# Bank layout of the key and value projections in the linear self-attention of a decoder-layer kernel, with their semaphore counts

A Trainium2 kernel in raw Bass, reviewed for correctness before it was run.

## The reference

~~~python
import numpy as np
import jax
import jax.numpy as jnp
def _softmax(x, axis=-1):
    return jax.nn.softmax(x, axis=axis)
def _gelu(x):
    return jax.nn.gelu(x, approximate=True)
def _silu(x):
    return jax.nn.silu(x)
def _sigmoid(x):
    return jax.nn.sigmoid(x)
def _layernorm(x, axis=-1, eps=1e-05):
    m = jnp.mean(x, axis=axis, keepdims=True)
    v = jnp.var(x, axis=axis, keepdims=True)
    return (x - m) / jnp.sqrt(v + eps)
def _scatter_add(tgt, idx, src, axis=0):
    return tgt.at[idx].add(src)
def _segment_sum(src, seg, n):
    return jax.ops.segment_sum(src, seg, n)
kernel_name = 'mk_decoder_postln_d1_seqx_r8_c13286'
def setup_inputs(seed: int=0):
    np.random.seed(seed)
    _w = jnp.asarray
    def _rec_inputs():
        import jax
        import jax.numpy as jnp
        _rk = jax.random.key(seed)
        x = -0.0002928 + 1 * jax.random.normal(jax.random.fold_in(_rk, 1), (16, 128, 128), jnp.float32)
        _lenS = 128 - jax.random.randint(jax.random.fold_in(_rk, 7), (16,), 0, max(1, 128 // 4) + 1, jnp.int32)
        _lenS2 = 128 - jax.random.randint(jax.random.fold_in(_rk, 8), (16,), 0, max(1, 128 // 4) + 1, jnp.int32)
        _ctx_1024P = jax.random.normal(jax.random.fold_in(_rk, 11), (16, 16, 128), jnp.float32)
        _ctx_1024c = jax.random.dirichlet(jax.random.fold_in(_rk, 511), 0.3 * jnp.ones((16,), jnp.float32), (16, 128))
        _ctx_1024t = jnp.einsum('bsk,bkd->bsd', _ctx_1024c, _ctx_1024P)
        _ctx_1024t = _ctx_1024t * jax.lax.rsqrt(jnp.mean(jnp.square(_ctx_1024t)) + 1e-12) * 0.953939
        ctx_1024 = -0.000514642 + 1.00011 * (_ctx_1024t + 0.3 * jax.random.normal(jax.random.fold_in(_rk, 611), (16, 128, 128), jnp.float32))
        return (x, ctx_1024)
    x, ctx_1024 = _rec_inputs()
    def _L0_attn_setup():
        import jax, jax.numpy as jnp
        import numpy as np
        EPS_LN = 1e-06
        STAB = 0.001
        def layer_norm(x, gamma, beta):
            mu = jnp.mean(x, axis=-1, keepdims=True)
            var = jnp.mean(jnp.square(x - mu), axis=-1, keepdims=True)
            return (x - mu) * jax.lax.rsqrt(var + EPS_LN) * gamma + beta
        key = jax.random.key(seed)
        B, L, E, H, F = (8, 256, 128, 16, 512)
        dh = E // H
        ks = jax.random.split(key, 12)
        s_attn = 1.0 / np.sqrt(E)
        s_ffn1 = 1.0 / np.sqrt(E)
        s_ffn2 = 1.0 / np.sqrt(F)
        return {'x': jax.random.normal(ks[0], (B, L, E), jnp.float32), 'gamma1': jnp.ones((E,), jnp.float32), 'beta1': jnp.zeros((E,), jnp.float32), 'wq': jax.random.normal(ks[1], (E, H, dh), jnp.float32) * s_attn, 'wk': jax.random.normal(ks[2], (E, H, dh), jnp.float32) * s_attn, 'wv': jax.random.normal(ks[3], (E, H, dh), jnp.float32) * s_attn, 'wo': jax.random.normal(ks[4], (H, dh, E), jnp.float32) * s_attn, 'w1': jax.random.normal(ks[5], (E, F), jnp.float32) * s_ffn1, 'b1': jnp.zeros((F,), jnp.float32), 'w2': jax.random.normal(ks[6], (F, E), jnp.float32) * s_ffn2, 'b2': jnp.zeros((E,), jnp.float32)}
    _L0_attn_all = _L0_attn_setup()
    _L0_attn_in = {k: v for k, v in _L0_attn_all.items() if k in ('gamma1', 'beta1', 'wq', 'wk', 'wv', 'wo', 'w1', 'b1', 'w2', 'b2')}
    del _L0_attn_all
    def _L0_xattn_setup():
        import jax, jax.numpy as jnp
        import numpy as np
        EPS = 1e-06
        ROPE_THETA = 10000.0
        def _layernorm(x, w, b):
            mu = jnp.mean(x, axis=-1, keepdims=True)
            var = jnp.var(x, axis=-1, keepdims=True)
            return (x - mu) * jax.lax.rsqrt(var + EPS) * w + b
        def _apply_rope(q):
            b, h, s, d = q.shape
            inv_freq = 1.0 / ROPE_THETA ** (jnp.arange(0, d, 2, dtype=jnp.float32) / d)
            ang = jnp.arange(s, dtype=jnp.float32)[:, None] * inv_freq[None, :]
            cos = jnp.cos(ang)[None, None]
            sin = jnp.sin(ang)[None, None]
            qp = q.reshape(b, h, s, d // 2, 2)
            qe, qo = (qp[..., 0], qp[..., 1])
            out = jnp.stack([qe * cos - qo * sin, qe * sin + qo * cos], axis=-1)
            return out.reshape(b, h, s, d)
        key = jax.random.key(seed)
        ks = jax.random.split(key, 8)
        b, s1, s2, qdim, kdim, H = (2, 256, 128, 128, 128, 16)
        hd = qdim // H
        sc = 0.02
        return {'x': jax.random.normal(ks[0], (b, s1, qdim), jnp.float32), 'y': jax.random.normal(ks[1], (b, s2, kdim), jnp.float32), 'q_w': jax.random.normal(ks[2], (qdim, qdim), jnp.float32) * sc, 'q_b': jnp.zeros((qdim,), jnp.float32), 'kv_w': jax.random.normal(ks[3], (2 * qdim, kdim), jnp.float32) * sc, 'kv_b': jnp.zeros((2 * qdim,), jnp.float32), 'qn_w': jnp.ones((hd,), jnp.float32), 'qn_b': jnp.zeros((hd,), jnp.float32), 'kn_w': jnp.ones((hd,), jnp.float32), 'kn_b': jnp.zeros((hd,), jnp.float32), 'out_w': jax.random.normal(ks[4], (qdim, qdim), jnp.float32) * sc, 'out_b': jnp.zeros((qdim,), jnp.float32)}
    _L0_xattn_all = _L0_xattn_setup()
    _L0_xattn_in = {k: v for k, v in _L0_xattn_all.items() if k in ('q_w', 'q_b', 'kv_w', 'kv_b', 'qn_w', 'qn_b', 'kn_w', 'kn_b', 'out_w', 'out_b')}
    del _L0_xattn_all
    def _L0_ffn_setup():
        import jax, jax.numpy as jnp
        import numpy as np
        HIDDEN = 128
        NUM_EXPERTS = 8
        TOP_K = 2
        B, S = (2, 256)
        key = jax.random.key(seed)
        k1, k2, k3, k4, k5 = jax.random.split(key, 5)
        d, dff, E = (HIDDEN, 4 * HIDDEN, NUM_EXPERTS)
        x = jax.random.normal(k1, (B, S, d), dtype=jnp.float32)
        W1 = jax.random.normal(k2, (E, d, dff), dtype=jnp.float32) * (1.0 / np.sqrt(d))
        b1 = jax.random.normal(k3, (E, dff), dtype=jnp.float32) * 0.01
        W2 = jax.random.normal(k4, (E, dff, d), dtype=jnp.float32) * (1.0 / np.sqrt(dff))
        b2 = jax.random.normal(k5, (E, d), dtype=jnp.float32) * 0.01
        return {'x': x, 'W1': W1, 'b1': b1, 'W2': W2, 'b2': b2}
    _L0_ffn_all = _L0_ffn_setup()
    _L0_ffn_in = {k: v for k, v in _L0_ffn_all.items() if k in ('W1', 'b1', 'W2', 'b2')}
    del _L0_ffn_all
    return {'x': x, 'ctx_1024': ctx_1024, 'L0_attn_gamma1': _L0_attn_in['gamma1'], 'L0_attn_beta1': _L0_attn_in['beta1'], 'L0_attn_wq': _L0_attn_in['wq'], 'L0_attn_wk': _L0_attn_in['wk'], 'L0_attn_wv': _L0_attn_in['wv'], 'L0_attn_wo': _L0_attn_in['wo'], 'L0_attn_w1': _L0_attn_in['w1'], 'L0_attn_b1': _L0_attn_in['b1'], 'L0_attn_w2': _L0_attn_in['w2'], 'L0_attn_b2': _L0_attn_in['b2'], 'L0_xattn_q_w': _L0_xattn_in['q_w'], 'L0_xattn_q_b': _L0_xattn_in['q_b'], 'L0_xattn_kv_w': _L0_xattn_in['kv_w'], 'L0_xattn_kv_b': _L0_xattn_in['kv_b'], 'L0_xattn_qn_w': _L0_xattn_in['qn_w'], 'L0_xattn_qn_b': _L0_xattn_in['qn_b'], 'L0_xattn_kn_w': _L0_xattn_in['kn_w'], 'L0_xattn_kn_b': _L0_xattn_in['kn_b'], 'L0_xattn_out_w': _L0_xattn_in['out_w'], 'L0_xattn_out_b': _L0_xattn_in['out_b'], 'L0_ffn_W1': _L0_ffn_in['W1'], 'L0_ffn_b1': _L0_ffn_in['b1'], 'L0_ffn_W2': _L0_ffn_in['W2'], 'L0_ffn_b2': _L0_ffn_in['b2']}
def reference(x, ctx_1024, L0_attn_gamma1, L0_attn_beta1, L0_attn_wq, L0_attn_wk, L0_attn_wv, L0_attn_wo, L0_attn_w1, L0_attn_b1, L0_attn_w2, L0_attn_b2, L0_xattn_q_w, L0_xattn_q_b, L0_xattn_kv_w, L0_xattn_kv_b, L0_xattn_qn_w, L0_xattn_qn_b, L0_xattn_kn_w, L0_xattn_kn_b, L0_xattn_out_w, L0_xattn_out_b, L0_ffn_W1, L0_ffn_b1, L0_ffn_W2, L0_ffn_b2):
    import jax
    import jax.numpy as jnp
    def _L0_attn_ref(x, gamma1, beta1, wq, wk, wv, wo, w1, b1, w2, b2):
        import jax, jax.numpy as jnp
        import numpy as np
        EPS_LN = 1e-06
        STAB = 0.001
        def layer_norm(x, gamma, beta):
            mu = jnp.mean(x, axis=-1, keepdims=True)
            var = jnp.mean(jnp.square(x - mu), axis=-1, keepdims=True)
            return (x - mu) * jax.lax.rsqrt(var + EPS_LN) * gamma + beta
        ln1 = layer_norm(x, gamma1, beta1)
        q = jnp.einsum('ble,ehd->blhd', ln1, wq)
        k = jnp.einsum('ble,ehd->blhd', ln1, wk)
        v = jnp.einsum('ble,ehd->blhd', ln1, wv)
        qp = jax.nn.relu(q) + STAB
        kp = jax.nn.relu(k) + STAB
        kvs = jnp.einsum('blhm,blhd->bhmd', kp, v)
        num = jnp.einsum('blhm,bhmd->blhd', qp, kvs)
        ksum = jnp.sum(kp, axis=1)
        den = jnp.einsum('blhm,bhm->blh', qp, ksum)
        att = num / den[..., None]
        attn_out = jnp.einsum('blhd,hde->ble', att, wo)
        add1 = attn_out + x
        ln2 = layer_norm(add1, gamma1, beta1)
        h = jax.nn.gelu(jnp.einsum('ble,ef->blf', ln2, w1) + b1, approximate=False)
        out2 = jax.nn.gelu(jnp.einsum('blf,fe->ble', h, w2) + b2, approximate=False)
        return out2 + add1
    def _L0_xattn_ref(x, y, q_w, q_b, kv_w, kv_b, qn_w, qn_b, kn_w, kn_b, out_w, out_b):
        import jax, jax.numpy as jnp
        import numpy as np
        EPS = 1e-06
        ROPE_THETA = 10000.0
        def _layernorm(x, w, b):
            mu = jnp.mean(x, axis=-1, keepdims=True)
            var = jnp.var(x, axis=-1, keepdims=True)
            return (x - mu) * jax.lax.rsqrt(var + EPS) * w + b
        def _apply_rope(q):
            b, h, s, d = q.shape
            inv_freq = 1.0 / ROPE_THETA ** (jnp.arange(0, d, 2, dtype=jnp.float32) / d)
            ang = jnp.arange(s, dtype=jnp.float32)[:, None] * inv_freq[None, :]
            cos = jnp.cos(ang)[None, None]
            sin = jnp.sin(ang)[None, None]
            qp = q.reshape(b, h, s, d // 2, 2)
            qe, qo = (qp[..., 0], qp[..., 1])
            out = jnp.stack([qe * cos - qo * sin, qe * sin + qo * cos], axis=-1)
            return out.reshape(b, h, s, d)
        b, s1, c = x.shape
        _, s2, _ = y.shape
        H = 16
        hd = c // H
        scale = hd ** (-0.5)
        q = (x @ q_w.T + q_b).reshape(b, s1, H, hd).transpose(0, 2, 1, 3)
        kv = (y @ kv_w.T + kv_b).reshape(b, s2, 2, H, hd).transpose(2, 0, 3, 1, 4)
        k, v = (kv[0], kv[1])
        q = _layernorm(q, qn_w, qn_b)
        k = _layernorm(k, kn_w, kn_b)
        q = _apply_rope(q) * scale
        attn = jnp.einsum('bhqd,bhkd->bhqk', q, k)
        attn = jax.nn.softmax(attn, axis=-1)
        o = jnp.einsum('bhqk,bhkd->bhqd', attn, v)
        o = o.transpose(0, 2, 1, 3).reshape(b, s1, c)
        return o @ out_w.T + out_b
    def _L0_ffn_ref(x, W1, b1, W2, b2):
        import jax, jax.numpy as jnp
        import numpy as np
        HIDDEN = 128
        NUM_EXPERTS = 8
        TOP_K = 2
        B, S = (2, 256)
        Bm, Sm, d = x.shape
        E = W1.shape[0]
        x_flat = x.reshape(-1, d)
        h = jnp.mod(x_flat[:, :TOP_K].sum(axis=1).astype(jnp.int32), E)
        sel = jnp.stack([h, jnp.mod(h + 1, E)], axis=1)
        def step(acc, params):
            e, W1e, b1e, W2e, b2e = params
            w = jnp.any(sel == e, axis=1).astype(x.dtype) / TOP_K
            y = jnp.maximum(x_flat @ W1e + b1e, 0.0) @ W2e + b2e
            return (acc + w[:, None] * y, None)
        init = jnp.zeros_like(x_flat)
        out_flat, _ = jax.lax.scan(step, init, (jnp.arange(E), W1, b1, W2, b2))
        return out_flat.reshape(Bm, Sm, d)
    x = _layernorm(x + _L0_attn_ref(x, L0_attn_gamma1, L0_attn_beta1, L0_attn_wq, L0_attn_wk, L0_attn_wv, L0_attn_wo, L0_attn_w1, L0_attn_b1, L0_attn_w2, L0_attn_b2), axis=-1)
    x = _layernorm(x + _L0_xattn_ref(x, ctx_1024, L0_xattn_q_w, L0_xattn_q_b, L0_xattn_kv_w, L0_xattn_kv_b, L0_xattn_qn_w, L0_xattn_qn_b, L0_xattn_kn_w, L0_xattn_kn_b, L0_xattn_out_w, L0_xattn_out_b), axis=-1)
    x = _layernorm(x + _L0_ffn_ref(x, L0_ffn_W1, L0_ffn_b1, L0_ffn_W2, L0_ffn_b2), axis=-1)
    return x
_drawn_inputs = setup_inputs
def setup_inputs(seed=0):
    import zlib
    import numpy as np
    out = dict(_drawn_inputs(seed))
    spreads = {'L0_attn_gamma1': (1.0, 0.2),
     'L0_attn_beta1': (0.0, 0.1),
     'L0_attn_b1': (0.0, 0.1),
     'L0_attn_b2': (0.0, 0.1),
     'L0_xattn_q_b': (0.0, 0.529),
     'L0_xattn_kv_b': (0.0, 0.1),
     'L0_xattn_qn_w': (1.0, 0.6),
     'L0_xattn_qn_b': (0.0, 1.527),
     'L0_xattn_kn_w': (1.0, 0.6),
     'L0_xattn_kn_b': (0.0, 2.0),
     'L0_xattn_out_b': (0.0, 0.1)}
    factors = {'L0_ffn_b1': 8.0, 'L0_ffn_b2': 8.0}
    for name, (base, spread) in spreads.items():
        noise = np.random.default_rng([zlib.crc32(name.encode()), seed]).standard_normal(out[name].shape)
        drawn = base * np.exp(spread * noise) if base else spread * noise
        out[name] = jnp.asarray(drawn.astype(out[name].dtype))
    for name, factor in factors.items():
        out[name] = (out[name] * factor).astype(out[name].dtype)
    return out
~~~

## The kernel before

This version failed with a data race:

~~~text
PsumBankConflict: PSUM bank conflict (core 0): Activation READ(ps) and the earlier DVE READ(ps) both use PSUM bank 4, partitions 0-31, and nothing orders them: the earlier instruction is DVE instruction #50 and engine Activation is only synchronized with DVE instructions through #48. Two engines may not access one 2048-byte PSUM bank within the same 32-partition quadrant at the same time, reads included and whether or not their bytes overlap (here partitions 0-127 on DVE and 0-127 on Activation): the bank is one single-ported RAM per partition and the hardware does not arbitrate. On trn2 the NEFF runs to completion and NRT reports TRAINIUM_NC_ERROR_TYPE_PSUM_COLLISION (NRT_EXEC_COMPLETED_WITH_ERR, code 1004), a colliding read can return corrupted data and a colliding Activation or DVE write is mostly dropped; measured for every pairing of a PE write, an Activation read or write and a DVE read or write in one block, clean across quadrants and across banks. Order the two with a semaphore wait, or put them on different banks. (neuron-cc's scheduler fences such pairs, in a pass concourse does not run; Tile serializes the accesses to each PSUM bank.)
[cut]
~~~

Parts that the change does not touch are left out, as marked.

~~~python
from contextlib import ExitStack
import numpy as np
import concourse.bass as bass
from concourse import mybir
F32 = mybir.dt.float32
BF16 = mybir.dt.bfloat16
I32 = mybir.dt.int32
U32 = mybir.dt.uint32
ALU = mybir.AluOpType
ACT = mybir.ActivationFunctionType
AX = mybir.AxisListType
P = 128
B = 16
H = 16
HD = 8
GB = 4
G = B // GB
W = GB * P
NTOK = B * P
NF = 4
NE = 8
SLOTS = B + NE - 1
ROW = P + 4
STAB = 0.001
NO_TOKEN = 65536.0
TERMS_K = (0, 0, 0, 1, 1, 2)
TERMS_Q = (0, 1, 2, 0, 1, 0)
KROWS = HD * len(TERMS_K)
HALF = 64
CONSTS = ("ident", "center", "mean8", "same_head", "rotate", "cos", "sin", "lower", "ones", "row0")
# ... lines 31 to 51 left out
def decoder_layer(nc, x, ctx_in, gamma1, beta1, wq, wk, wv, wo, w1, b1, w2, b2, q_w, q_b, kv_w, kv_b,
                  qn_w, qn_b, kn_w, kn_b, out_w, out_b, eW1, eb1, eW2, eb2, consts, ones_row, out):
    q_scr = nc.dram_tensor("q_parts_scratch", (3, P, NTOK), BF16).ap()
    k_scr = nc.dram_tensor("k_parts_scratch", (3, P, NTOK), BF16).ap()
    sorted_scr = nc.dram_tensor("sorted_scratch", (SLOTS * P, ROW), F32).ap()
    out_rows = out.rearrange("b s e -> (b s) e")
    with ExitStack() as ctx:
        def sb(name, shape, dt=F32):
            return ctx.enter_context(nc.sbuf_tensor(name, shape, dt))
        def sem(name):
            return ctx.enter_context(nc.semaphore(name))
        X = sb("X", [P, NTOK])
        N = sb("N", [P, NTOK])
        LNT = sb("LNT", [P, NTOK])
        QP = sb("QP", [P, NTOK])
        KP = sb("KP", [P, NTOK])
        V = sb("V", [P, NTOK])
        ADD = sb("ADD", [P, NTOK])
        CTX = sb("CTX", [P, NTOK])
        KVS = sb("KVS", [P, B, P + H + 4])
        PART = sb("PART", [P, 2, 3, W], BF16)
        QPK = sb("QPK", [P, H // 2, NTOK], BF16)
        KPK = sb("KPK", [P, H // 2, NTOK], BF16)
        EW1 = sb("EW1", [P, NE, NF * P])
        EW2 = sb("EW2", [P, NE, NF, P])
        VAUG = sb("VAUG", [P, B, H, HD + 1])
        EXPS = CTX[:, :].rearrange("p (r w) -> p r w", r=4)
        qpk_f = QPK[:, :, :].rearrange("p i t -> p (i t)").bitcast(F32)
        kpk_f = KPK[:, :, :].rearrange("p i t -> p (i t)").bitcast(F32)
        HT = qpk_f[:, 0:4096].rearrange("p (r c w) -> p r c w", r=2, c=NF)
        CTXT = qpk_f[:, 4096:6144]
        X2 = KVS[:, :, 0:ROW]
        XS = kpk_f[:, 0:SLOTS * ROW].rearrange("p (s r) -> p s r", s=SLOTS)
        XST = qpk_f[:, 0:SLOTS * P]
        HE = kpk_f[:, SLOTS * ROW:SLOTS * ROW + 2 * NF * P].rearrange("p (c t) -> p c t", c=2 * NF)
        C = sb("C", [P, len(CONSTS) * P + 64])
        K = {n: C[:, i * P:(i + 1) * P] for i, n in enumerate(CONSTS)}
# ... lines 89 to 91 left out
        WQ = sb("WQ", [P, P])
        WKV = sb("WKV", [P, 2 * P])
        WO = sb("WO", [P, P])
        W1 = sb("W1", [P, NF * P])
        W2 = sb("W2", [P, NF, P])
        XW = sb("XW", [P, 4, P])
        XWT = sb("XWT", [P, 4, P])
        cols = sb("cols", [P, 24])
        GAMMA, BETA, QB, KB, QNW, QNB, KNW, KNB, QBC, KBC = (cols[:, i:i + 1] for i in range(10))
# ... lines 101 to 109 left out
        RD = sb("RD", [P, B, H])
        M = sb("M", [P, 2, H])
        NEGM = sb("NEGM", [H, 2, P], BF16)
# ... lines 113 to 115 left out
        OH = V[:, 0:P].rearrange("p (b e) -> p b e", e=NE)
# ... lines 117 to 122 left out
        XBS = ADD[:, 0:P]
        RES = ADD[:, P:3 * P].rearrange("p (a e) -> p a e", a=2)
        OUTN = ADD[:, 3 * P:4 * P]
# ... lines 126 to 129 left out
        ps = ctx.enter_context(nc.psum_tensor("ps", [P, 8, W], F32))
        def cs(g):
            return slice(g * W, (g + 1) * W)
        def blk(t, b):
            return t[:, b * P:(b + 1) * P]
        def rows_of(t, g):
# ... lines 136 to 154 left out
        s_q = sem("s_q"); s_kv = sem("s_kv")
        s_qp = sem("s_qp"); s_kp = sem("s_kp"); s_v = sem("s_v")
        s_kvs = sem("s_kvs"); s_kvsm = sem("s_kvsm")
        s_num = sem("s_num"); s_rd1 = sem("s_rd1"); s_att = sem("s_att")
# ... lines 159 to 198 left out
        def _(sp):
# ... lines 200 to 206 left out
            sp.dma_start(WQ[:, :], wq.rearrange("e h d -> e (h d)")).then_inc(ld_attn, 16)
            sp.dma_start(WKV[:, 0:P], wk.rearrange("e h d -> e (h d)")).then_inc(ld_attn, 16)
            sp.dma_start(WKV[:, P:2 * P], wv.rearrange("e h d -> e (h d)")).then_inc(ld_attn, 16)
            sp.dma_start(WO[:, :], wo.rearrange("h d e -> (h d) e")).then_inc(ld_attn, 16)
            sp.dma_start(W1[:, :], w1).then_inc(ld_attn, 16)
# ... lines 212 to 252 left out
                sp.wait_ge(s_negm, b + 1)
                for par in range(2):
                    r = HALF * par + KROWS
                    sp.dma_start(QPK[r:r + 1, :, b * P:(b + 1) * P],
                                 NEGM[par * 8:par * 8 + 8, b % 2, :]).then_inc(s_mrow[b % 2], 16)
            sp.wait_ge(s_sort, 16 * B)
            sp.wait_ge(s_sc, 4 * B)
            sp.dma_start(XS, sorted_scr.rearrange("(s p) r -> p s r", p=P)).then_inc(s_xs, 16)
        @block.tensor
        def _(pe):
            mm = nc.tensor.matmul
            def transposes(bank, src, g, done, k=GB):
                for j in range(k):
                    last = nc.tensor.transpose(ps[:, bank, j * P:(j + 1) * P], blk(src, g * GB + j), K["ident"])
                last.then_inc(done, 1)
            pe.wait_ge(ld_const, 16)
            pe.wait_ge(ld_xw, 48)
            pe.wait_ge(ld_small, 16 * 12)
            for n, right in enumerate((K["center"], K["center"], K["ident"], K["ident"])):
                mm(ps[:, 7, n * P:(n + 1) * P], XW[:, n, :], right, start=True, stop=True)
            mm(ps[:, 6, 0:1], K["center"], QB, start=True, stop=True)
            mm(ps[:, 6, 1:2], K["center"], KB, start=True, stop=True).then_inc(s_prep, 1)
            def norm_T(n):
                for g in range(G):
                    pe.wait_ge(s_norm[n], g + 1)
                    if g >= 2:
                        pe.wait_ge(s_lnT[n], g - 1)
                    transposes(g % 2, N, g, s_nT[n])
            norm_T(0)
            pe.wait_ge(ld_attn, 16 * 6)
            pe.wait_ge(s_xwt, 2)
            for g in range(G):
                pe.wait_ge(s_lnT[0], g + 1)
                if g >= 2:
                    pe.wait_ge(s_qp, g - 1)
                mm(ps[:, 2 + g % 2, :], WQ[:, :], LNT[:, cs(g)], start=True, stop=True).then_inc(s_q, 1)
                if g >= 2:
                    pe.wait_ge(s_kp, g - 1)
                    pe.wait_ge(s_v, g - 1)
                for j in range(GB):
                    last = mm(ps[:, 4 + 2 * (g % 2) + j // 2, (j % 2) * 2 * P:(j % 2 + 1) * 2 * P],
                              blk(LNT, g * GB + j), WKV[:, :], start=True, stop=True)
                last.then_inc(s_kv, 1)
            for g in range(G):
                pe.wait_ge(s_kp, g + 1)
                pe.wait_ge(s_v, g + 1)
                if g == 0:
                    pe.wait_ge(s_lnT[0], G)
                    pe.wait_ge(s_qp, G)
                if g >= 2:
                    pe.wait_ge(s_kvsm, g - 1)
                for j in range(GB):
                    b = g * GB + j
                    mm(ps[:, g % 2, j * P:(j + 1) * P], blk(KP, b), blk(V, b), start=True, stop=True)
                    last = mm(ps[:, 2 + g % 2, j:j + 1], blk(KP, b), K["ones"][:, 0:1], start=True, stop=True)
                last.then_inc(s_kvs, 1)
            for g in range(G):
                pe.wait_ge(s_kvsm, g + 1)
                if g == 0:
                    pe.wait_ge(s_kp, G)
                    pe.wait_ge(s_v, G)
                if g >= 2:
                    pe.wait_ge(s_att, g - 1)
                for j in range(GB):
                    b = g * GB + j
                    last = mm(ps[:, 4 + 2 * (g % 2) + j // 2, (j % 2) * 2 * P:(j % 2) * 2 * P + P + H],
                              blk(QP, b), KVS[:, b, 0:P + H], start=True, stop=True)
                last.then_inc(s_num, 1)
            for g in range(G):
                pe.wait_ge(s_att, g + 1)
                if g == 0:
                    pe.wait_ge(s_kvsm, G)
                if g >= 2:
                    pe.wait_ge(s_attTs, g - 1)
                transposes(g % 2, KP, g, s_attT)
            for g in range(G):
                pe.wait_ge(s_attTs, g + 1)
                if g >= 2:
                    pe.wait_ge(s_add, g - 1)
                for j in range(GB):
                    last = mm(ps[:, 2 + g % 2, j * P:(j + 1) * P], blk(QP, g * GB + j), WO[:, :], start=True, stop=True)
                last.then_inc(s_ao, 1)
            pe.wait_ge(s_attTs, G)
            norm_T(1)
            def ffn1(g):
                pe.wait_ge(s_lnT[1], g + 1)
                for c in range(NF):
                    if g >= 1:
                        pe.wait_ge(s_g1, NF * (g - 1) + c + 1)
                    mm(ps[:, 4 + c, :], W1[:, c * P:(c + 1) * P], LNT[:, cs(g)], start=True, stop=True).then_inc(s_f1, 1)
            def ffn2(g):
                pe.wait_ge(s_g1, NF * (g + 1))
# ... lines 345 to 348 left out
                for j in range(GB):
                    o = ps[:, 2 + g % 2, j * P:(j + 1) * P]
                    for c in range(NF):
                        mm(o, HT[:, g % 2, c, j * P:(j + 1) * P], W2[:, c, :], start=(c == 0), stop=False)
                    last = mm(o, K["row0"], rows[:, 0, :], start=False, stop=True)
                last.then_inc(s_f2, 1)
            pe.wait_ge(s_att, G)
# ... lines 356 to 366 left out
            for g in range(G):
# ... lines 368 to 370 left out
                if g >= 2:
                    pe.wait_ge(s_n8[0], g - 1)
                    pe.wait_ge(s_sq[0], g - 1)
                mm(ps[:, 2 + g % 2, :], XWT[:, 1, :], CTXT[:, cs(g)], start=True, stop=True).then_inc(s_kc, 1)
                if g == 0:
                    pe.wait_ge(s_g1, NF * G)
                if g >= 2:
                    pe.wait_ge(s_vaug, g - 1)
                for j in range(GB):
                    last = mm(ps[:, 4 + g % 2, j * P:(j + 1) * P], blk(CTXT, g * GB + j), XWT[:, 2, :], start=True, stop=True)
                last.then_inc(s_v2, 1)
                pe.wait_ge(s_sq[0], g + 1)
                if g >= 2:
                    pe.wait_ge(s_lv[0], g - 1)
                mm(ps[:, 6 + g % 2, :], K["mean8"], QP[:, cs(g)], start=True, stop=True).then_inc(s_var[0], 1)
            pe.wait_ge(s_cTs, G)
            norm_T(2)
            for g in range(G):
# ... lines 389 to 391 left out
                if g >= 2:
                    pe.wait_ge(s_n8[1], g - 1)
                mm(ps[:, 2 + g % 2, :], XWT[:, 0, :], LNT[:, cs(g)], start=True, stop=True).then_inc(s_qc, 1)
                pe.wait_ge(s_sq[1], g + 1)
                if g == 0:
                    pe.wait_ge(s_lv[0], G)
                if g >= 2:
                    pe.wait_ge(s_lv[1], g - 1)
                mm(ps[:, 6 + g % 2, :], K["mean8"], QP[:, cs(g)], start=True, stop=True).then_inc(s_var[1], 1)
            for g in range(G):
                pe.wait_ge(s_aff[1], g + 1)
                if g == 0:
                    pe.wait_ge(s_vaug, G)
                if g >= 2:
                    pe.wait_ge(s_t2, g - 1)
                mm(ps[:, 4 + g % 2, :], K["rotate"], V[:, cs(g)], start=True, stop=True).then_inc(s_rot, 1)
            def unit(u):
                b, r = divmod(u, 4)
                return b, r % 2, r // 2
            def scores_for_max(u):
# ... lines 412 to 420 left out
                for j in range(4):
                    last = mm(ps[:, u % 2, j * P:(j + 1) * P], QPK[HALF * par:HALF * par + KROWS, 4 * half + j, t],
                              KPK[HALF * par:HALF * par + KROWS, 4 * half + j, t], start=True, stop=True)
                last.then_inc(s_sm, 1)
            def max_T(b):
# ... lines 426 to 431 left out
            def scores(u):
# ... lines 433 to 442 left out
                for j in range(4):
                    last = mm(ps[:, 2 + u % 3, j * P:(j + 1) * P], KPK[HALF * par:HALF * par + KROWS + 1, 4 * half + j, t],
                              QPK[HALF * par:HALF * par + KROWS + 1, 4 * half + j, t], start=True, stop=True)
                last.then_inc(s_sc, 1)
            def times_v(u):
# ... lines 448 to 453 left out
                for j in range(4):
                    h = 2 * (4 * half + j) + par
                    last = mm(ps[:, 5 + b % 2, h * 9:h * 9 + 9], EXPS[:, u % 4, j * P:(j + 1) * P], VAUG[:, b, h, :],
                              start=True, stop=True)
                last.then_inc(s_pv, 1)
            AHEAD = 2
# ... lines 460 to 474 left out
            for g in range(G):
# ... lines 476 to 479 left out
                if g >= 2:
                    pe.wait_ge(s_oTs, g - 1)
                transposes(g % 2, KP, g, s_oT)
            for g in range(G):
                pe.wait_ge(s_oTs, g + 1)
                if g >= 2:
                    pe.wait_ge(s_y2, g - 1)
                for j in range(GB):
                    last = mm(ps[:, 2 + g % 2, j * P:(j + 1) * P], blk(QP, g * GB + j), XWT[:, 3, :], start=True, stop=True)
                last.then_inc(s_pr, 1)
            pe.wait_ge(s_oh, 1)
            pe.wait_ge(s_negm, B)
            oh = OH[:, :, :].rearrange("p b e -> p (b e)")
            mm(ps[:, 7, 0:P], K["lower"], oh, start=True, stop=True)
            mm(ps[:, 7, P:2 * P], K["ones"], oh, start=True, stop=True).then_inc(s_rank, 1)
            pe.wait_ge(s_xs, 16)
            pe.wait_ge(s_oTs, G)
# ... lines 497 to 505 left out
            pe.wait_ge(ld_exp, 16 * 3)
            reg = [pe.value_load(cnti[0:1, 1, h:h + 1], min_val=0, max_val=SLOTS) for h in range(NE + 1)]
            for h in range(NE):
                with pe.Fori(reg[h], reg[h + 1]) as t:
                    pe.wait_ge(s_hb, t)
                    pe.wait_ge(s_ha, t)
                    for c in range(2 * NF):
                        e = (h + c // NF) % NE
                        last = mm(ps[:, c // NF, (c % NF) * P:(c % NF + 1) * P], EW1[:, e, (c % NF) * P:(c % NF + 1) * P],
                                  XST[:, bass.ds(t * P, P)], start=True, stop=True)
                    last.then_inc(s_h, 1)
                    pe.wait_ge(s_ha, t + 1)
                    pe.wait_ge(s_hb, t + 1)
                    pe.wait_ge(s_res, t)
                    for c in range(2 * NF):
                        e = (h + c // NF) % NE
                        last = mm(ps[:, 2, 0:P], HE[:, c, :], EW2[:, e, c % NF, :], start=(c == 0), stop=(c == 2 * NF - 1))
                    last.then_inc(s_ye, 1)
        @block.scalar
        def _(act):
            A = nc.scalar.activation
            def inv_std(n, g, eps):
                act.wait_ge(s_mv[n], g + 1)
                b = slice(g * GB, (g + 1) * GB)
                A(lnv[:, n, b], mv[:, n, b, 1], ACT.Ln, bias=eps).then_inc(s_lnv[n], 1)
                act.wait_ge(s_lnv[n], g + 1)
                A(rstd[:, n, b], lnv[:, n, b], ACT.Exp, scale=-0.5).then_inc(s_rstd[n], 1)
            for g in range(G):
                inv_std(0, g, 1e-6)
            act.wait_ge(s_prep, 1)
            nc.scalar.copy(XWT[:, :, :].rearrange("p n e -> p (n e)"), ps[:, 7, :]).then_inc(s_xwt, 1)
            nc.scalar.copy(cols[:, 8:10], ps[:, 6, 0:2]).then_inc(s_xwt, 1)
            def affine_T(n):
                for g in range(G):
                    act.wait_ge(s_nT[n], g + 1)
                    A(LNT[:, cs(g)], ps[:, g % 2, :], ACT.Identity, bias=BETA, scale=GAMMA).then_inc(s_lnT[n], 1)
            act.wait_ge(ld_small, 16 * 12)
            affine_T(0)
            for g in range(G):
                act.wait_ge(s_kv, g + 1)
                for i in range(2):
                    last = nc.scalar.copy(V[:, (g * GB + 2 * i) * P:(g * GB + 2 * i + 2) * P].rearrange("p (b e) -> p b e", b=2),
                                          ps[:, 4 + 2 * (g % 2) + i, :].rearrange("p (b e) -> p b e", b=2)[:, :, P:2 * P])
                last.then_inc(s_v, 1)
            for g in range(G):
                act.wait_ge(s_attT, g + 1)
                nc.scalar.copy(QP[:, cs(g)], ps[:, g % 2, :]).then_inc(s_attTs, 1)
            for g in range(G):
                inv_std(1, g, 1e-6)
            affine_T(1)
            for g in range(G + 1):
                if g < G:
                    for c in range(NF):
                        act.wait_ge(s_f1, NF * g + c + 1)
                        if g >= 2 and c == 0:
                            act.wait_ge(s_f2, g - 1)
                        A(HT[:, g % 2, c, :], ps[:, 4 + c, :], ACT.Gelu, bias=B1C[:, c:c + 1]).then_inc(s_g1, 1)
                if g >= 1:
                    act.wait_ge(s_f2, g)
                    A(LNT[:, cs(g - 1)], ps[:, 2 + (g - 1) % 2, :], ACT.Gelu).then_inc(s_g2, 1)
            for g in range(G):
                act.wait_ge(s_cT, g + 1)
                nc.scalar.copy(CTXT[:, cs(g)], ps[:, g % 2, :]).then_inc(s_cTs, 1)
            def square(t, g, done_mm, bias):
                act.wait_ge(done_mm, g + 1)
                if t == 1:
                    act.wait_ge(s_lo[0], g + 1)
                A(QP[:, cs(g)], ps[:, 2 + g % 2, :], ACT.Square, bias=bias).then_inc(s_sq[t], 1)
            def head_inv_std(t, g):
                act.wait_ge(s_var[t], g + 1)
                A(KP[:, cs(g)], ps[:, 6 + g % 2, :], ACT.Ln, bias=1e-6).then_inc(s_lv[t], 1)
                act.wait_ge(s_lv[t], g + 1)
                A(KP[:, cs(g)], KP[:, cs(g)], ACT.Exp, scale=-0.5).then_inc(s_rs[t], 1)
            def parts(t, g, src, rest):
                act.wait_ge((s_aff[0], s_qh)[t], g + 1)
                if g >= 2:
                    act.wait_ge(s_scr[t], 16 * (g - 1))
                if t == 1 and g < 2:
                    act.wait_ge(s_scr[0], 16 * G)
                nc.scalar.copy(PART[:, g % 2, 0, :], src[:, cs(g)]).then_inc(s_hi[t], 1)
                act.wait_ge(s_r1[t], g + 1)
                nc.scalar.copy(PART[:, g % 2, 1, :], rest[:, cs(g)]).then_inc(s_mid[t], 1)
            for g in range(G + 1):
                if g < G:
# ... lines 590 to 595 left out
            for g in range(G):
                act.wait_ge(s_nT[2], g + 1)
                nc.scalar.copy(LNT[:, cs(g)], ps[:, g % 2, :]).then_inc(s_lnT[2], 1)
            for g in range(G):
                square(1, g, s_qc, QBC)
                head_inv_std(1, g)
            for g in range(G):
                parts(1, g, ADD, KP)
            def negate_max(b):
                act.wait_ge(s_mT, b + 1)
# ... lines 606 to 618 left out
            for g in range(G):
                act.wait_ge(s_oT, g + 1)
                nc.scalar.copy(QP[:, cs(g)], ps[:, g % 2, :]).then_inc(s_oTs, 1)
            for g in range(G):
                act.wait_ge(s_y2, g + 1)
# ... lines 624 to 627 left out
            for n in range((SLOTS + 3) // 4):
                act.wait_ge(s_xsT, n + 1)
                k = min(4, SLOTS - 4 * n)
                nc.scalar.copy(XST[:, 4 * n * P:(4 * n + k) * P], ps[:, n % 2, 0:k * P]).then_inc(s_xst, 1)
            act.wait_ge(s_cnt, 1)
            act.wait_ge(ld_exp, 16 * 3)
            reg = [act.value_load(cnti[0:1, 1, h:h + 1], min_val=0, max_val=SLOTS) for h in range(NE + 1)]
            for h in range(NE):
                with act.Fori(reg[h], reg[h + 1]) as t:
                    act.wait_ge(s_h, t + 1)
                    act.wait_ge(s_ye, t)
                    for c in range(NF):
                        last = A(HE[:, c, :], ps[:, 0, c * P:(c + 1) * P], ACT.Relu, bias=EB1[:, h, c:c + 1])
                    last.then_inc(s_ha, 1)
                    act.wait_ge(s_emv, t + 1)
                    A(emv[:, 2:3], emv[:, 1:2], ACT.Ln, bias=1e-5).then_inc(s_elv, 1)
                    act.wait_ge(s_elv, t + G + 1)
                    A(emv[:, 3:4], emv[:, 2:3], ACT.Exp, scale=-0.5).then_inc(s_ers, 1)
        @block.vector
        def _(dve):
            ts, tt, stt = nc.vector.tensor_scalar, nc.vector.tensor_tensor, nc.vector.scalar_tensor_tensor
            n_st = [0]
            def mean_var(src, n, g, done):
                for j in range(GB):
                    b = g * GB + j
                    nc.vector.bn_stats(st[:, b, :], src(b)).then_inc(s_st, 1)
                    n_st[0] += 1
                for j in range(GB):
                    b = g * GB + j
                    dve.wait_ge(s_st, n_st[0] - GB + 1 + j)
                    last = nc.vector.bn_aggr(mv[:, n, b, :], st[:, b, :])
                last.then_inc(done, 1)
            def normalise(dst, src, n, g, ready, done):
                dve.wait_ge(ready, g + 1)
                for j in range(GB):
                    b = g * GB + j
                    last = ts(dst(b), src(b), mv[:, n, b, 0:1], rstd[:, n, b:b + 1], ALU.subtract, ALU.mult)
                last.then_inc(done, 1)
            for g in range(G):
                dve.wait_ge(ld_x[g], 16)
                mean_var(lambda b: blk(X, b), 0, g, s_mv[0])
            for g in range(G):
                normalise(lambda b: blk(N, b), lambda b: blk(X, b), 0, g, s_rstd[0], s_norm[0])
            for g in range(G):
                dve.wait_ge(s_q, g + 1)
                ts(QP[:, cs(g)], ps[:, 2 + g % 2, :], 0.0, STAB, ALU.max, ALU.add).then_inc(s_qp, 1)
                dve.wait_ge(s_kv, g + 1)
                for i in range(2):
                    last = ts(KP[:, (g * GB + 2 * i) * P:(g * GB + 2 * i + 2) * P].rearrange("p (b e) -> p b e", b=2),
                              ps[:, 4 + 2 * (g % 2) + i, :].rearrange("p (b e) -> p b e", b=2)[:, :, 0:P],
                              0.0, STAB, ALU.max, ALU.add)
                last.then_inc(s_kp, 1)
            dve.wait_ge(ld_const, 16)
            for g in range(G):
                dve.wait_ge(s_kvs, g + 1)
                b = slice(g * GB, (g + 1) * GB)
                tt(KVS[:, b, 0:P], bank_rows(g % 2), K["same_head"][:, None, :].to_broadcast([P, GB, P]), ALU.mult)
                tt(KVS[:, b, P:P + H], ps[:, 2 + g % 2, 0:GB][:, :, None].to_broadcast([P, GB, H]),
                   head_mask[:, None, :].to_broadcast([P, GB, H]), ALU.mult).then_inc(s_kvsm, 1)
            for g in range(G):
                dve.wait_ge(s_num, g + 1)
                for i in range(2):
                    o = ps[:, 4 + 2 * (g % 2) + i, :].rearrange("p (b e) -> p b e", b=2)
                    b = slice(g * GB + 2 * i, g * GB + 2 * i + 2)
                    nc.vector.reciprocal(RD[:, b, :], o[:, :, P:P + H]).then_inc(s_rd1, 1)
                for j in range(GB):
                    b = g * GB + j
                    dve.wait_ge(s_rd1, 2 * g + j // 2 + 1)
                    o = ps[:, 4 + 2 * (g % 2) + j // 2, (j % 2) * 2 * P:(j % 2) * 2 * P + P]
                    last = tt(blk(KP, b).rearrange("p (h d) -> p h d", d=HD), o.rearrange("p (h d) -> p h d", d=HD),
                              RD[:, b, :][:, :, None].to_broadcast([P, H, HD]), ALU.mult)
                last.then_inc(s_att, 1)
            for g in range(G):
                dve.wait_ge(s_ao, g + 1)
                tt(ADD[:, cs(g)], ps[:, 2 + g % 2, :], X[:, cs(g)], ALU.add).then_inc(s_add, 1)
                dve.wait_ge(s_add, g + 1)
                mean_var(lambda b: blk(ADD, b), 1, g, s_mv[1])
            for g in range(G):
                normalise(lambda b: blk(N, b), lambda b: blk(ADD, b), 1, g, s_rstd[1], s_norm[1])
            for g in range(G):
                dve.wait_ge(s_g2, g + 1)
                dve.wait_ge(s_2x, g + 1)
                tt(LNT[:, cs(g)], LNT[:, cs(g)], X[:, cs(g)], ALU.add).then_inc(s_y, 1)
                dve.wait_ge(s_y, g + 1)
                mean_var(lambda b: blk(LNT, b), 2, g, s_mv[2])
            def head_norm(t, g, bias):
                dve.wait_ge(s_rs[t], g + 1)
                stt(out=V[:, cs(g)], in0=ps[:, 2 + g % 2, :], scalar=bias, in1=KP[:, cs(g)],
                    op0=ALU.add, op1=ALU.mult).then_inc(s_n8[t], 1)
            dve.wait_ge(s_va1, 1)
            for g in range(G):
                dve.wait_ge(s_v2, g + 1)
                for j in range(GB):
                    last = tt(VAUG[:, g * GB + j, :, 0:HD], ps[:, 4 + g % 2, j * P:(j + 1) * P].rearrange("p (h d) -> p h d", d=HD),
                              rows[:, 1, :].rearrange("p (h d) -> p h d", d=HD), ALU.add)
                last.then_inc(s_vaug, 1)
                head_norm(0, g, KBC)
            for g in range(G):
                normalise(lambda b: blk(N, b), lambda b: blk(LNT, b), 2, g, s_rstd[2], s_norm[2])
            for g in range(G):
                dve.wait_ge(s_lo[0], g + 1)
                head_norm(1, g, QBC)
            for g in range(G):
# ... lines 731 to 734 left out
                dve.wait_ge(s_t2, g + 1)
                tt(ADD[:, cs(g)], ADD[:, cs(g)], QP[:, cs(g)], ALU.add).then_inc(s_qh, 1)
            def maxima(u):
                b, r = divmod(u, 4)
# ... lines 739 to 742 left out
                c = par * 8 + half * 4
                nc.vector.tensor_reduce(M[:, b % 2, c:c + 4], bank_rows(u % 2), AX.X, ALU.max).then_inc(s_max, 1)
            def attention_rows(b):
                dve.wait_ge(s_pv, 4 * (b + 1))
                o = ps[:, 5 + b % 2, 0:H * 9].rearrange("p (h d) -> p h d", d=9)
                nc.vector.reciprocal(RD[:, b, :], o[:, :, HD]).then_inc(s_rd2, 1)
                dve.wait_ge(s_rd2, b + 1)
                tt(blk(KP, b).rearrange("p (h d) -> p h d", d=HD), o[:, :, 0:HD],
                   RD[:, b, :][:, :, None].to_broadcast([P, H, HD]), ALU.mult).then_inc(s_on, 1)
            for u in range(8):
# ... lines 753 to 760 left out
            for g in range(G):
                dve.wait_ge(s_pr, g + 1)
                dve.wait_ge(s_x1b, g + 1)
                tt(N[:, cs(g)], ps[:, 2 + g % 2, :], X[:, cs(g)], ALU.add).then_inc(s_y, 1)
                dve.wait_ge(s_y, G + g + 1)
                mean_var(lambda b: blk(N, b), 3, g, s_y2)
            dve.wait_ge(s_x2id, 1)
            for g in range(G):
                normalise(lambda b: X2[:, b, 0:P], lambda b: blk(N, b), 3, g, s_ers, s_x2)
            steps = [0]
            def step(ins):
# ... lines 772 to 775 left out
            SUM, MAG, NEAR, UP, NEG, HH = (rt[:, i, :] for i in range(6))
            step(tt(SUM, X2[:, :, 0], X2[:, :, 1], ALU.add))
            step(stt(out=MAG, in0=SUM, scalar=-1.0, in1=SUM, op0=ALU.mult, op1=ALU.max))
            step(nc.vector.tensor_copy(rti[:, 0, :], MAG))
            step(nc.vector.tensor_copy(NEAR, rti[:, 0, :]))
            step(tt(UP, NEAR, MAG, ALU.is_gt))
            step(tt(NEAR, NEAR, UP, ALU.subtract))
            step(ts(NEG, SUM, 0.0, -2.0, ALU.is_lt, ALU.mult))
            step(stt(out=HH, in0=NEG, scalar=1.0, in1=NEAR, op0=ALU.add, op1=ALU.mult))
            step(ts(HH, HH, 32.0, None, ALU.add))
            step(nc.vector.tensor_copy(rti[:, 0, :], HH))
            step(ts(rti[:, 1, :], rti[:, 0, :], NE - 1, None, ALU.bitwise_and))
            step(nc.vector.tensor_copy(HH, rti[:, 1, :]))
            tt(OH[:, :, :], HH[:, :, None].to_broadcast([P, B, NE]), expert_no[:, None, :].to_broadcast([P, B, NE]),
# ... lines 790 to 793 left out
            for d in (1, 2, 4, 8):
                nc.vector.tensor_copy(tot[:, 1 - a, 0:d, :], tot[:, a, 0:d, :])
                step(tt(tot[:, 1 - a, d:B, :], tot[:, a, d:B, :], tot[:, a, 0:B - d, :], ALU.add))
                a = 1 - a
            step(ts(cnt[:, 0, :], tot[:, a, B - 1, :], P - 1.0, None, ALU.add))
            step(nc.vector.tensor_copy(cnti[:, 0, 0:NE], cnt[:, 0, :]))
            step(ts(cnti[:, 0, 0:NE], cnti[:, 0, 0:NE], 7, None, ALU.arith_shift_right))
            step(nc.vector.tensor_copy(cnt[:, 0, :], cnti[:, 0, 0:NE]))
            step(ts(cnt[:, 0, :], cnt[:, 0, :], 1.0, None, ALU.max))
            nc.vector.memset(starts[:, :, :], 0.0)
            step(nc.vector.tensor_copy(cnt[:, 1, :], cnt[:, 0, :]))
            c = 1
            for d in (1, 2, 4):
                nc.vector.tensor_copy(cnt[:, 3 - c, 0:d], cnt[:, c, 0:d])
                step(tt(cnt[:, 3 - c, d:NE], cnt[:, c, d:NE], cnt[:, c, 0:NE - d], ALU.add))
                c = 3 - c
            step(nc.vector.tensor_copy(starts[:, 0, 1:NE + 1], cnt[:, c, :]))
            nc.vector.tensor_copy(cnti[:, 1, :], starts[:, 0, :]).then_inc(s_cnt, 1)
            step(ts(starts[:, 1, :], starts[:, 0, :], float(P), None, ALU.mult))
            step(tt(rank[:, :, :], ps[:, 7, 0:P].rearrange("p (b e) -> p b e", e=NE),
                    starts[:, 1, 0:NE][:, None, :].to_broadcast([P, B, NE]), ALU.add))
            step(tt(rank[:, 1:B, :], rank[:, 1:B, :], tot[:, a, 0:B - 1, :], ALU.add))
            step(tt(rank[:, :, :], rank[:, :, :], OH[:, :, :], ALU.mult))
            step(nc.vector.tensor_reduce(HH, rank[:, :, :], AX.X, ALU.add))
# ... lines 818 to 821 left out
            for h in range(NE):
                with dve.Fori(reg[h], reg[h + 1]) as t:
# ... lines 824 to 829 left out
                    dve.wait_ge(s_xb, t + 1)
                    stt(out=RES[:, 0, :], in0=ps[:, 2, 0:P], scalar=0.5, in1=XBS[:, :], op0=ALU.mult, op1=ALU.add).then_inc(s_res, 1)
                    dve.wait_ge(s_res, t + 1)
                    nc.vector.bn_stats(est[:, :], RES[:, 0, :]).then_inc(s_est, 1)
# ... lines 834 to 837 left out
                    dve.wait_ge(s_out, t * 16)
                    ts(OUTN[:, :], RES[:, 0, :], emv[:, 0:1], emv[:, 3:4], ALU.subtract, ALU.mult).then_inc(s_outn, 1)
        @block.gpsimd
        def _(pool):
# ... lines 842 to 845 left out
            for g in range(G):
                pool.wait_ge(s_add, g + 1)
                tt(X[:, cs(g)], X[:, cs(g)], ADD[:, cs(g)], ALU.add).then_inc(s_2x, 1)
            def low(t, g, src, rest):
                pool.wait_ge(s_hi[t], g + 1)
# ... lines 851 to 853 left out
            for g in range(G):
                pool.wait_ge(s_n8[0], g + 1)
                ts(V[:, cs(g)], V[:, cs(g)], KNW, KNB, ALU.mult, ALU.add).then_inc(s_aff[0], 1)
                low(0, g, V, QP)
            for g in range(G):
                pool.wait_ge(s_norm[2], g + 1)
                tt(rows_of(X, g), rows_of(N, g), rows[:, 2, :][:, None, :].to_broadcast([P, GB, P]), ALU.add).then_inc(s_x1b, 1)
            for g in range(G):
                pool.wait_ge(s_n8[1], g + 1)
                ts(V[:, cs(g)], V[:, cs(g)], QNW, QNB, ALU.mult, ALU.add).then_inc(s_aff[1], 1)
                pool.wait_ge(s_aff[1], g + 1)
                tt(rows_of(ADD, g), rows_of(V, g), K["cos"][:, None, :].to_broadcast([P, GB, P]), ALU.mult).then_inc(s_t1, 1)
# ... lines 866 to 872 left out
            tt(EB2P[:, 0:NE - 1, :], EB2[:, 0:NE - 1, :], EB2[:, 1:NE, :], ALU.add)
            tt(EB2P[:, NE - 1, :], EB2[:, NE - 1, :], EB2[:, 0, :], ALU.add).then_inc(s_eb2, 1)
            pool.wait_ge(s_eb2, 1)
            ts(EB2P[:, :, :], EB2P[:, :, :], 0.5, 1.0, ALU.mult, ALU.mult).then_inc(s_eb2, 1)
            pool.wait_ge(s_pos, 1)
            pool.wait_ge(s_x2, G)
# ... lines 879 to 887 left out
            for h in range(NE):
                with pool.Fori(reg[h], reg[h + 1]) as t:
                    pool.wait_ge(s_res, t)
                    pool.wait_ge(s_h, t + 1)
                    tt(XBS[:, :], XS[:, bass.ds(t, 1), 0:P].rearrange("p a e -> p (a e)"), EB2P[:, h, :], ALU.add).then_inc(s_xb, 1)
                    pool.wait_ge(s_out, t * 16)
                    nc.gpsimd.tensor_copy(tok_u[:, :], XS[:, bass.ds(t, 1), P:P + 1].rearrange("p a e -> p (a e)")).then_inc(s_tok, 1)
# ... lines 895 to 901 left out
_INS = ['x', 'ctx_1024', 'L0_attn_gamma1', 'L0_attn_beta1', 'L0_attn_wq', 'L0_attn_wk', 'L0_attn_wv', 'L0_attn_wo',
# ... lines 903 to 905 left out
_PER_HEAD = ('L0_xattn_qn_w', 'L0_xattn_qn_b', 'L0_xattn_kn_w', 'L0_xattn_kn_b')
def kernel(**inputs):
# ... lines 908 to 913 left out
    def give(name, a):
        arrays[name] = a
        args.append(nc.dram_tensor(name, a.shape, _mybir.dt.from_np(a.dtype), kind="ExternalInput").ap())
    for name in _INS:
        a = _np.ascontiguousarray(inputs[name])
        if name in _PER_HEAD:
            a = _np.ascontiguousarray(_np.tile(a, H).reshape(P, 1))
# ... lines 921 to 925 left out
    args.append(nc.dram_tensor("out_0_dram", (B, P, P), F32, kind="ExternalOutput").ap())
# ... lines 927 to 930 left out
~~~

## The change

The K and V projections of each group of four batches are to land in separate PSUM banks, so that VectorE evacuates K and ScalarE evacuates V without sharing a bank. TensorE runs the four K matmuls first and then the four V matmuls, and it raises `s_kv` after each set. Each evacuation then becomes one full-bank instruction instead of two strided half-bank instructions.

~~~diff
--- before.py
+++ after.py
@@ -288,12 +288,13 @@
                 mm(ps[:, 2 + g % 2, :], WQ[:, :], LNT[:, cs(g)], start=True, stop=True).then_inc(s_q, 1)
                 if g >= 2:
                     pe.wait_ge(s_kp, g - 1)
                     pe.wait_ge(s_v, g - 1)
-                for j in range(GB):
-                    last = mm(ps[:, 4 + 2 * (g % 2) + j // 2, (j % 2) * 2 * P:(j % 2 + 1) * 2 * P],
-                              blk(LNT, g * GB + j), WKV[:, :], start=True, stop=True)
-                last.then_inc(s_kv, 1)
+                for i in range(2):
+                    for j in range(GB):
+                        last = mm(ps[:, 4 + 2 * (g % 2) + i, j * P:(j + 1) * P],
+                                  blk(LNT, g * GB + j), WKV[:, i * P:(i + 1) * P], start=True, stop=True)
+                    last.then_inc(s_kv, 1)
             for g in range(G):
                 pe.wait_ge(s_kp, g + 1)
                 pe.wait_ge(s_v, g + 1)
                 if g == 0:
@@ -541,13 +542,10 @@
                     A(LNT[:, cs(g)], ps[:, g % 2, :], ACT.Identity, bias=BETA, scale=GAMMA).then_inc(s_lnT[n], 1)
             act.wait_ge(ld_small, 16 * 12)
             affine_T(0)
             for g in range(G):
-                act.wait_ge(s_kv, g + 1)
-                for i in range(2):
-                    last = nc.scalar.copy(V[:, (g * GB + 2 * i) * P:(g * GB + 2 * i + 2) * P].rearrange("p (b e) -> p b e", b=2),
-                                          ps[:, 4 + 2 * (g % 2) + i, :].rearrange("p (b e) -> p b e", b=2)[:, :, P:2 * P])
-                last.then_inc(s_v, 1)
+                act.wait_ge(s_kv, 2 * g + 2)
+                nc.scalar.copy(V[:, cs(g)], ps[:, 5 + 2 * (g % 2), :]).then_inc(s_v, 1)
             for g in range(G):
                 act.wait_ge(s_attT, g + 1)
                 nc.scalar.copy(QP[:, cs(g)], ps[:, g % 2, :]).then_inc(s_attTs, 1)
             for g in range(G):
@@ -670,14 +668,10 @@
                 normalise(lambda b: blk(N, b), lambda b: blk(X, b), 0, g, s_rstd[0], s_norm[0])
             for g in range(G):
                 dve.wait_ge(s_q, g + 1)
                 ts(QP[:, cs(g)], ps[:, 2 + g % 2, :], 0.0, STAB, ALU.max, ALU.add).then_inc(s_qp, 1)
-                dve.wait_ge(s_kv, g + 1)
-                for i in range(2):
-                    last = ts(KP[:, (g * GB + 2 * i) * P:(g * GB + 2 * i + 2) * P].rearrange("p (b e) -> p b e", b=2),
-                              ps[:, 4 + 2 * (g % 2) + i, :].rearrange("p (b e) -> p b e", b=2)[:, :, 0:P],
-                              0.0, STAB, ALU.max, ALU.add)
-                last.then_inc(s_kp, 1)
+                dve.wait_ge(s_kv, 2 * g + 1)
+                ts(KP[:, cs(g)], ps[:, 4 + 2 * (g % 2), :], 0.0, STAB, ALU.max, ALU.add).then_inc(s_kp, 1)
             dve.wait_ge(ld_const, 16)
             for g in range(G):
                 dve.wait_ge(s_kvs, g + 1)
                 b = slice(g * GB, (g + 1) * GB)
~~~

## The check

The check is the build for the chip, then a run in the instruction-level simulator with its race detector on. The run must end, and the outputs must be finite and agree with the reference within bounds. The ways it can end:

A. it passes
B. a data race: two accesses to the same memory (SBUF, PSUM or DRAM) that nothing orders, a PSUM bank conflict among them
C. a semaphore race: a wait that different increments can meet, or an increment or clear that is not ordered with a wait and can change what the wait sees
D. deadlock or hang: instructions wait on each other for ever, whether the build finds the cycle, the simulator stops, or the run times out
E. NaN or inf turns up in an output or on the way
F. wrong values: finite, but they differ from the reference by more than the check allows
G. a read of memory that was never written or still holds another tile's data, or an access out of bounds
H. the build refuses the kernel: no space, an operand or instruction that the hardware rules do not allow, or a check of the builder such as low-precision accumulation
I. the chip stops the program with an error

## The review, before the run

**Banks in the changed phase.** K goes to bank `4 + 2 * (g % 2) + 0` and V to the next one. Groups 0 and 2 use banks 4 and 5, and groups 1 and 3 use banks 6 and 7. VectorE reads only 4 and 6, through `ps[:, 4 + 2 * (g % 2), :]`. ScalarE reads only 5 and 7, through `ps[:, 5 + 2 * (g % 2), :]`. The reported pair, two readers on bank 4, is gone. While VectorE drains bank 4, TensorE may still write bank 5, which is a different bank.

**Counts.** `s_kv` rises by two per group, to 8 in total, and only TensorE raises it. K of group g is complete at 2g+1 and V at 2g+2. The waits are `s_kv, 2 * g + 1` on VectorE and `s_kv, 2 * g + 2` on ScalarE, so both match. `s_kp` and `s_v` still rise once per group. The waits `g - 1`, `g + 1` and `G` on them therefore keep their meaning.

**Reuse before and after.**
- Banks 6 and 7 held the weight preparation, which ScalarE read. TensorE waits for `s_xwt, 2` before the loop.
- Group 2 rewrites banks 4 and 5 after `s_kp` and `s_v` reach 1, and group 3 does the same for 6 and 7 at 2.
- The numerator phase rewrites banks 4 to 7 after `s_kp, G` and `s_v, G`.

**Layout and shapes.** Block j fills columns j·128 to j·128+127, so a whole-bank copy to `cs(g)` puts batch `g * GB + j` where `blk(KP, b)` and `blk(V, b)` read it. `WKV[:, 0:P]` is wk and `WKV[:, P:2 * P]` is wv, matching i = 0 and 1. Each output is 128 fp32 columns, and four of them fill one 2 KiB bank exactly. Each matmul is a complete `start=True, stop=True` group. The PSUM page of the Trainium skill says that a later start clears status bits and leaves data, so neighbouring blocks survive.

**Progress.** TensorE finishes `norm_T(0)` before this loop, and ScalarE finishes `affine_T(0)` before its V copies. Group 2 needs only the evacuations of group 0. No cycle appears.

**Other banks shared by ScalarE and VectorE.** The old run stopped early, so later pairs need their own check.
- In both head norms, ScalarE `square` and VectorE `head_norm` read bank `2 + g % 2`. The chain `s_sq`, `s_var`, `s_lv`, `s_rs` orders them, and the bank's rewrite waits on `s_n8`.
- Banks 0 and 1 pass from ScalarE to VectorE for KVS after `s_lnT[0], G`, and back after `s_kvsm, G`.
- Banks 2 and 3 pass from the VectorE adds to the ScalarE GELU. TensorE's wait on `s_norm[1]` follows every add in VectorE order.
- Banks 4 and 5 pass from GELU to the V bias add after `s_g1, NF * G`.
- Bank 7 passes from the row maxima to the ranks after `s_negm, B`.
- In the expert loop, ScalarE reads bank 0 and VectorE reads bank 2. TensorE waits for `s_ha`, `s_hb` and `s_res` before it rewrites them.

**Numerics.** The arithmetic of K and V is unchanged. Expert choice truncates a sum of two normalised features, so a token near an integer could flip. The three-part bf16 split with six products keeps score errors small.

**Least trusted place.** `act.wait_ge(s_scr[t], 16 * (g - 1))` guards `PART[g % 2]`. If the stores of groups g−2 and g−1 can be in flight together on that one semaphore, partial increments of both could meet the wait. The DMA page of the Trainium skill warns of this. The SyncE lines that could serialise these stores are left out. The rest of the kernel after the first conflict also lacks a recorded clean run.

Chances: A 67%, B 10%, C 8%, D 2%, E 1%, F 8%, G 2%, H 1%, I 1%.

Forecast: A.

## The result

The version passed the check.

## Why

**The cause that went away.** In the version before, each of the four banks held K and V for two batches. VectorE read columns `0:P` of each pair and ScalarE read columns `P:2 * P`. Both were released by the same `s_kv, g + 1`, and nothing ordered one reader against the other. The tool named this: Activation READ(ps) against DVE READ(ps) on bank 4, and it states that reads count even where their bytes do not overlap. The change touches only this phase and the kernel now passes, so the two runs decide that the new layout removes that conflict.

**One reader per bank.** VectorE reads `ps[:, 4 + 2 * (g % 2), :]`, which is bank 4, 6, 4, 6 over the four trips. ScalarE reads `ps[:, 5 + 2 * (g % 2), :]`, which is bank 5, 7, 5, 7. No semaphore between the two engines is needed. Giving K and V separate columns of a shared bank would not have been enough, since the old version already did that.

**The counts.** `last.then_inc(s_kv, 1)` now stands inside `for i in range(2)`, so `s_kv` goes 1, 2 for group 0 and ends at 8.

| Group | K ready | VectorE wait `2 * g + 1` | V ready | ScalarE wait `2 * g + 2` |
|---|---|---|---|---|
| 0 | 1 | 1 | 2 | 2 |
| 1 | 3 | 3 | 4 | 4 |
| 2 | 5 | 5 | 6 | 6 |
| 3 | 7 | 7 | 8 | 8 |

Had ScalarE kept `g + 1`, its first wait would be met at 1, after K only, and it would read bank 5 beside the V matmuls. Had VectorE kept `g + 1`, its second trip would be released at 2, before K of group 1 was written to bank 6. Both slips are not run.

**K read while V is written.** VectorE may start on bank 4 as soon as `s_kv` is 1, while TensorE fills bank 5. This is safe here because the outer loop index `i` selects the bank. The same early signal with K and V in one bank would have set a VectorE read against a TensorE write (not run).

**Reuse of the banks.** Group 2 returns to banks 4 and 5 and group 3 to banks 6 and 7. TensorE first waits `s_kp, g - 1` and `s_v, g - 1`, which is 1 and then 2. Each evacuation still raises its semaphore once per group, so these waits and the later `s_kp, G` and `s_v, G` needed no edit. Moving the `s_kp` or `s_v` increment to a finer grain would have released them too early.

**Layout.** Block `j` of a bank is batch `g * GB + j`, and `cs(g)` spans the same four batches in the same order. One full-bank instruction on each engine therefore replaces the two strided ones. A reader that kept the old `[:, :, 0:P]` view would have taken every second block of the new bank (not run). Each block is one complete matmul with `start=True, stop=True`, so a later start in the bank clears written-bits but no finished data.

**What is not settled.** The earlier run stopped at its first conflict, so its tool text does not show whether other conflicts would have followed the first. The pass covers the rest of the kernel as a whole. It does not say which line keeps each later hand-over safe where the lines are left out, such as the SyncE stores behind `s_scr`. It also covers only the inputs that were run, and these set the trip counts of the expert loops.

## On a chip

Nothing shown ran on a chip. The Trainium skill's page "ScalarE: Activation LUTs" measures `Exp` up to 165 ULP off on trn2 for inputs in [1,2), and this kernel builds its inverse deviations from `Ln` and `Exp` and then truncates a sum to choose an expert. A token close to an integer could therefore take another expert on silicon than in the reference, which a simulator pass does not exclude.

## The review in hindsight

The review forecast a pass, and the check agreed. The deciding step was to write out the banks for each engine, 4 and 6 against 5 and 7, and then to set `s_kv` values 2g+1 and 2g+2 against the two new waits. It also checked that `s_kp` and `s_v` still rise once per group, so the waits outside the diff keep their meaning.

Going on to the later banks that ScalarE and VectorE share was right as well, since the old run had stopped at its first conflict. Those hand-overs agree with the printed waits, for example `s_lnT[0], G`, `s_kvsm, G` and `s_g1, NF * G`.

One flaw is real but small. The line on bank 7 passing "from the row maxima to the ranks" is listed as settled, although the bodies of `max_T` and `negate_max` are mostly left out. `pe.wait_ge(s_negm, B)`, the rank matmuls and VectorE's read of the ranks from bank 7 are printed; any use of bank 7 for the row maxima is not. That item should have been marked as inferred, as the review did for the stores behind `s_scr`. The `s_scr` doubt itself was fairly stated; the run raised no fault there, but the lines that would explain why are not printed.

## What to carry to other kernels

When two engines drain the same matmul results, give each engine its own PSUM bank or its own 32-partition quadrants, or order the two reads; separate columns of one bank within the same quadrant still conflict, reads against reads included. When a producer starts to signal more often, recompute every wait on that semaphore as a table over all trips, and confirm that the consumers' own semaphores keep their old rate. If an early signal lets one reader start before the producer is done, check that the remaining writes go to another bank or another 32-partition quadrant.
